# A change to a kernel

A Trainium2 kernel in raw Bass for eight cores. Each change is traced through the code before it is run; then its result is given, and at the end why.

## The inputs

From the reference program:

~~~python
kernel_name = 'mk_flamingo_gated_d1_seqx_r4_c58f4e'
~~~

The reference program's inputs, by name, type and shape, before any split over the cores:

~~~text
x: float32 [4, 1024, 256]
ctx_1024: float32 [4, 77, 256]
mask_BxS2_ff1: float32 [4, 77]
g_xattn: float32 [1]
g_ffn: float32 [1]
L0_xattn_wq: float32 [256, 256]
L0_xattn_wk: float32 [256, 256]
L0_xattn_wv: float32 [256, 256]
L0_xattn_ln_gamma: float32 [256]
L0_xattn_ln_beta: float32 [256]
L0_xattn_dense_w: float32 [256, 256]
L0_xattn_dense_b: float32 [256]
L0_ffn_wqkv: float32 [2, 256, 1536]
L0_ffn_q_scale: float32 [2, 64]
L0_ffn_k_scale: float32 [2, 64]
L0_ffn_wo: float32 [2, 512, 256]
L0_ffn_ln_g: float32 [2, 256]
L0_ffn_ln_b: float32 [2, 256]
L0_ffn_w1: float32 [2, 256, 1364]
L0_ffn_b1: float32 [2, 1364]
L0_ffn_w2: float32 [2, 682, 256]
L0_ffn_b2: float32 [2, 256]
~~~

## The kernel

This version passes the check below. Parts that the changes do not touch are left out, as marked.

~~~python
from contextlib import ExitStack
import numpy as np
import concourse.bass as bass
from concourse import mybir
from concourse.alu_op_type import AluOpType as ALU
ACT = mybir.ActivationFunctionType
AX = mybir.AxisListType
F32 = mybir.dt.float32
BF16 = mybir.dt.bfloat16
F32R = mybir.dt.float32r
P = 128
D = 256
DC = D // P
NB, S = 4, 1024
CTX = 77
LAYERS = 2
# ... lines 17 to 22 left out
H, HD = 8, 64
INNER = H * HD
# ... lines 25 to 32 left out
T = 6
# ... lines 34 to 40 left out
XG = 2
NXG = QT // XG
W1_PIECES = 4
YG = 2
NYG = T // YG
def position_tables(first_token):
    half = np.arange(0, HD, 2, dtype=np.float32)
# ... lines 48 to 53 left out
    scale = (base[None, :] ** power[:, None]).astype(np.float32)
    scale = np.concatenate([scale, scale], -1)
# ... lines 56 to 78 left out
COL_W = COL["b1"] + LAYERS * 2 * NM
def program(nc, ctx_in, x_seq, x_own, xw_in, dw, rows_in, cols_in, kv_rows_in, wqkv, wo, w1, w2,
            tables_in, masks_in, blocks_in, ident_in, out):
    ctx = ExitStack()
    with ctx:
        place = {"": -(-nc.sbuf_base // 64) * 64}
        def sb(name, shape, dt=F32, over=None, skip=0):
            words = int(np.prod(shape[1:])) * (2 if dt == BF16 else 4) // 4
            place[name] = place[over] + 4 * skip if over else place[""]
            if not over:
                place[""] += -(-words * 4 // 32) * 32
            return nc.alloc_sbuf_tensor_at(name, shape, dt, offset=place[name])
# ... lines 91 to 94 left out
        state = sb("state", [P, T, D])
        x1 = sb("x1", [P, T, D])
        ident = sb("ident", [P, P])
        identb = sb("identb", [P, P], BF16)
        rows = sb("rows", [P, ROW_W])
        cols = sb("cols", [P, COL_W])
        tanh_g = sb("tanh_g", [P, 2])
# ... lines 102 to 116 left out
        tab = sb("tab", [P, LAYERS, T, 2, 2, HD])
        mask_sb = sb("mask_sb", [P, 2, 2, P], BF16)
        XW = T * P + 2
        xT = sb("xT", [P, 2, DC, XW], F32R)
        probs = sb("probs", [P, 2, 4, 2 * P])
        pT = sb("pT", [P, 2, 4, 2, P])
        kH = sb("kH", [P, HP, T, P], F32R)
        spare = sb("spare", [P, HP * T * P])
# ... lines 125 to 131 stand in the diff
        qS = sb("qS", [P, 2, HP, P], F32R)
        negmax = sb("negmax", [P, 2, H])
        rowmax = sb("rowmax", [P, 2, H])
        lsum = sb("lsum", [P, 2, H])
        linv = sb("linv", [P, H])
        linv_wide = sb("linv_wide", [P, INNER], over="spare")
        oraw = sb("oraw", [P, HP, P], over="spare", skip=INNER)
# ... lines 139 to 150 left out
        hid = sb("hid", [P, NM, NMAX], over="values", skip=INNER)
        hidl = sb("hidl", [P, NM, NMAX], F32R, over="hid")
        hidh = sb("hidh", [P, NM, NMAX], F32R, over="probs")
        gel = sb("gel", [P, 2, NMAX], over="probs", skip=NM * NMAX)
        minus_half = sb("minus_half", [P, 8])
        ones = sb("ones", [P, P])
        ps = [ctx.enter_context(nc.psum_tensor(f"ps{i}", [P, 512], F32)) for i in range(8)]
# ... lines 158 to 165 stand in the diff
        cmv = sb("cmv", [CTX, 2, 2])
        cve = sb("cve", [CTX, 2])
        crs = sb("crs", [CTX, 2])
        xq = sb("xq", [P, QT, D], over="kL")
        xT_all = sb("xT_all", [P, DC, S], over="probs")
        qn = sb("qn", [P, 2 * XG, D], over="onorm")
        qTs = sb("qTs", [P, DC, QT, P], over="values")
# ... lines 173 to 177 left out
        ctx_sb = sb("ctx_sb", [CTX, D], over="kH", skip=3328)
# ... lines 179 to 183 left out
        st_of, mv_of, ve_of, rs_of, nm_of = (
# ... lines 185 to 187 left out
        d_ctx, d_xw, d_rows, d_cols, d_own, d_dense, d_blocks, d_small, d_attn_w, d_output_w, d_tab, d_ffn_w, d_out = sems(
            "d_ctx d_xw d_rows d_cols d_own d_dense d_blocks d_small d_attn_w d_output_w d_tab d_ffn_w d_out")
        d_xq = [sem(f"d_xq{k}") for k in range(NXG)]
        d_xkv = sem("d_xkv")
        d_kv_rows = sem("d_kv_rows")
        d_ident = sem("d_ident")
        d_tab1 = sem("d_tab1")
        d_shifted = [sem(f"d_shifted{t}") for t in range(T)]
        consts_set, vp_ones, column_zeroed, tanh_done, folded, tab_ready = sems(
            "consts_set vp_ones column_zeroed tanh_done folded tab_ready")
        attn_hi, attn_lo, attn_lo_pool, w1_rounded, w1_split, w2_rounded, w2_split = sems(
            "attn_hi attn_lo attn_lo_pool w1_rounded w1_split w2_rounded w2_split")
        ctxT_ps, ctxT_ready, means_set, weights_mean, wq_centred, ctx_projected, ctx_stats, ctx_moments, ctx_var, ctx_rstd, ctx_normed, ctx_features = sems(
            "ctxT_ps ctxT_ready means_set weights_mean wq_centred ctx_projected ctx_stats ctx_moments ctx_var ctx_rstd ctx_normed ctx_features")
        key_values_ps, key_values_ready = sems("key_values_ps key_values_ready")
        st_done, mv_done, ve_done, rs_done, std_inverted, normed = (
# ... lines 204 to 206 left out
        beta_added, xT_ps, xT_ready, queries_ps, xqT_ps, relu_ready, qprime_ready, attended, dense_b_set = sems(
            "beta_added xT_ps xT_ready queries_ps xqT_ps relu_ready qprime_ready attended dense_b_set")
        z_sums_ready, z_ready, att_ready, attT_ps, attT_ready, dense_done, y_centred, x1_ready, x_ready = sems(
            "z_sums_ready z_ready att_ready attT_ps attT_ready dense_done y_centred x1_ready x_ready")
        halo_normed, ones_set, x1_gated, tab1_ready = sems("halo_normed ones_set x1_gated tab1_ready")
        hT_ps, hT_ready, hTlo_ready, v_proj, k_proj, q_proj, v_ready = sems(
            "hT_ps hT_ready hTlo_ready v_proj k_proj q_proj v_ready")
        k_squared, k_summed, k_clipped, k_inverted = sems("k_squared k_summed k_clipped k_inverted")
        q_squared, q_summed, q_clipped, q_inverted = sems("q_squared q_summed q_clipped q_inverted")
# ... lines 216 to 238 left out
        def row(name, width, at=0, parts=P):
            return rows[0:parts, ROW[name] + at:ROW[name] + at + width]
        def col(name, at=0, width=1, parts=P):
            return cols[0:parts, COL[name] + at:COL[name] + at + width]
# ... lines 243 to 245 left out
            return ps[5] if t else ps[0]
        def kT_bank(t):
# ... lines 248 to 253 stand in the diff
            return ps[4 + k % 2]
        def xqT_bank(k):
# ... lines 256 to 275 left out
        def _(sp):
            x_view = x_seq.rearrange("(a i m) d -> i a m d", i=2, m=QT)
            def load_x(k):
                for i in range(2):
                    sp.dma_start(xq[i * P // 2:(i + 1) * P // 2, k * XG:(k + 1) * XG, :], x_view[i, :, k * XG:(k + 1) * XG, :])\
                      .then_inc(d_xq[k], 16)
# ... lines 282 to 298 stand in the diff
                sp.dma_start(wo_in, wo[l].rearrange("(c p) n -> p c n", p=P)).then_inc(d_output_w, 16)
            def load_ffn_weights(l):
                sp.dma_start(w1_in, w1[l].rearrange("(c p) n -> p c n", p=P)).then_inc(d_ffn_w, 16)
                sp.dma_start(w2_in[0:MC, 0:NM - 1, :], w2[l][0:MC * (NM - 1), :].rearrange("(m p) n -> p m n", p=MC))\
                  .then_inc(d_ffn_w, 16)
                sp.dma_start(w2_in[0:MW[-1], NM - 1, :], w2[l][MC * (NM - 1):HID, :]).then_inc(d_ffn_w, 16)
            def load_shifted(l, t):
                half = slice(P, D)
                sp.wait_ge(x_attn, q_before(l, t) + 1)
                if l:
                    sp.wait_ge(hn_ready, q_before(l - 1, t) + 1)
                sp.dma_start(shifted[1:P - 1, t, :], state[0:P - 2, t, half]).then_inc(d_shifted[t], 16)
# ... lines 311 to 316 stand in the diff
            sp.dma_start(tab[:, 1, :, :, :, :], tables_in).then_inc(d_tab1, 16)
            for l in range(LAYERS):
                for t in range(1, T):
                    load_shifted(l, t)
                    if t == T - 3 and l + 1 < LAYERS:
                        sp.wait_ge(q_proj, q_before(l, T - 1) + 1)
                        load_qkv_weights(l + 1)
                if l + 1 < LAYERS:
                    load_output_weights(l + 1)
                    sp.wait_ge(x_ready, T + OWN * (l + 1))
                    load_ffn_weights(l + 1)
            out_view = out.rearrange("(w p) d -> p w d", p=P)
            for t in range(1, T):
                sp.wait_ge(summed_out, t)
                sp.dma_start(out_view[:, t - 1, :], x1[:, t, :]).then_inc(d_out, 16)
            sp.wait_ge(d_out, 16 * OWN)
        @block.gpsimd
        def _(pool):
# ... lines 335 to 337 left out
            pool.memset(f32(xT[:, 1, 1, 0:1]), 0.0).then_inc(column_zeroed, 1)
            pool.memset(minus_half[:, :], -0.5).then_inc(consts_set, 1)
            pool.wait_ge(consts_set, 1)
            def inverse_std(t, k, done):
                pool.wait_ge(ve_done[t], k + 1)
                pool.tensor_tensor(rs_of[t, k][:, :], ve_of[t, k][:, :], minus_half[:, 0:NORM_TILES[t][0]], ALU.pow)\
                    .then_inc(done, 1)
            def rstd_and_shift(t, k):
                inverse_std(t, k, std_inverted[t])
# ... lines 347 to 377 stand in the diff
                invert_norms(t, q_before(l, t), 1, q_clipped, q_inverted)
            def rotate_keys(l, t):
# ... lines 380 to 382 left out
                src = khat[:, :].rearrange("p (h d) -> p h d", h=H)
                pool.tensor_tensor(rot[:, 1, 0, :].rearrange("p (h d) -> p h d", h=H), src,
# ... lines 385 to 387 left out
                for a in range(2):
                    ins = pool.tensor_tensor(
                        dst[:, :, 1 - a, :], src[:, :, a, :],
                        tab[:, l, t:t + 1, 1, 1, a * 32:a * 32 + 32].to_broadcast((P, H, 32)), ALU.mult)
                ins.then_inc(k_prod, 1)
            def split_w1(l, piece, pieces):
                width = DC * 2 * HID // pieces
                part = slice(piece * width, (piece + 1) * width)
# ... lines 396 to 412 left out
            def group_rstd(l, g):
                n = len(GROUPS[g])
                pool.wait_ge(ffn_var, l * NG + g + 1)
                pool.tensor_tensor(frs[:, 0:n], fve[:, 0:n], minus_half[:, 0:n], ALU.pow).then_inc(ffn_rstd, 1)
# ... lines 417 to 420 left out
            def add_b2(l, g):
                for t in GROUPS[g]:
# ... lines 423 to 425 left out
                    pool.tensor_tensor(state[:, t, :], state[:, t, :], row("b2", D, l * D), ALU.add).then_inc(b2_added, 1)
            def split_hid(l, g):
                width = len(GROUPS[g]) * P
                for m in range(NM):
                    pool.wait_ge(hid_hi, (l * NG + g) * NM + m + 1)
# ... lines 431 to 449 stand in the diff
                for t in range(1, T):
                    if t == T - 1:
                        group_rstd(l, 0)
                    if t > 1 or l:
# ... lines 454 to 463 stand in the diff
                    if t == 4:
                        split_w2(l)
# ... lines 466 to 478 left out
        def _(act):
            def copy_ctxT():
                act.wait_ge(ctxT_ps, 1)
                act.activation(ctxT[:, :, 0:CTX], ps[6][:, 0:D].rearrange("p (c t) -> p c t", c=DC)[:, :, 0:CTX],
                               ACT.Copy).then_inc(ctxT_ready, 1)
            def normalise(t, k, src, dst):
                for j in range(NORM_TILES[t][0]):
                    act.wait_ge(rs_done[t], k + 1)
                    act.activation(dst(j), src(j), ACT.Identity, bias=nm_of[t, k][:, j:j + 1],
                                   scale=rs_of[t, k][:, j:j + 1]).then_inc(normed[t], 1)
            def x_in(k):
                act.wait_ge(xT_ps, k + 1)
                act.activation(xT_all[:, :, k * XG * P:(k + 1) * XG * P], xT_bank(k)[:, :].rearrange("p (c t) -> p c t", c=DC),
                               ACT.Copy).then_inc(xT_ready, 1)
            def q_in(k):
                normalise("lnq", k, lambda j: ps[k][:, j * D:(j + 1) * D], lambda j: qn[:, k % 2 * XG + j, :])
            def q_out(k):
                act.wait_ge(xqT_ps, k + 1)
                act.wait_ge(d_cols, 16)
                for c in range(DC):
                    act.activation(qTs[:, c, k * XG:(k + 1) * XG, :],
                                   xqT_bank(k)[:, c * D:(c + 1) * D].rearrange("p (j t) -> p j t", j=XG),
                                   ACT.Relu, bias=col("q_beta", c), scale=col("q_gamma", c)).then_inc(relu_ready, 1)
            def round_attn(l):
                act.wait_ge(d_attn_w, (l + 1) * 16)
                for loaded, hi, _ in attn_parts()[0:3]:
                    act.activation(hi, loaded, ACT.Copy).then_inc(attn_hi, 1)
            def round_output(l):
                act.wait_ge(d_output_w, (l + 1) * 16)
# ... lines 508 to 527 stand in the diff
                act.wait_ge(attT_ps, n + 1)
                act.activation(attT[:, :, 4 * n:4 * n + 4, :],
                               att_bank(n)[:, :].rearrange("p (h i a) -> p i h a", h=4, i=2), ACT.Copy).then_inc(attT_ready, 1)
            def inner_input(k):
                for j in range(YG):
                    t = k * YG + j
# ... lines 534 to 547 stand in the diff
                act.wait_ge(k_summed, n)
                act.wait_ge(k_proj, n + 1)
                act.activation(sq[:, 0, :], k_bank(t)[:, :], ACT.Square).then_inc(k_squared, 1)
            def square_q(l, t):
                n = q_before(l, t)
                act.wait_ge(q_summed, n)
                act.wait_ge(q_prod, n + 1)
                act.activation(sq[:, 1, :], ps[4][:, :], ACT.Square).then_inc(q_squared, 1)
            def copy_v(l, t):
                act.wait_ge(v_proj, kv_before(l, t) + 1)
                act.activation(values[:, value_slot(l, t), :], v_bank(t)[:, :], ACT.Copy).then_inc(v_ready, 1)
            def round_q(l, t):
                act.wait_ge(qT_ps, q_before(l, t) + 1)
                act.activation(qS[:, 0, :, :], ps[4][:, :].rearrange("p (h t) -> p h t", h=HP), ACT.Copy).then_inc(q_hi, 1)
            def round_k(l, t):
                act.wait_ge(kT_ps, kv_before(l, t) + 1)
                act.activation(kH[:, :, t, :], kT_bank(t)[:, :].rearrange("p (h t) -> p h t", h=HP), ACT.Copy)\
                   .then_inc(k_hi, 1)
            def exps(l, t, a):
                n = q_before(l, t)
                act.wait_ge(pT_ps, 2 * n)
                for i in range(4):
                    h = 4 * a + 2 * (i % 2) + i // 2
                    act.wait_ge(bias_ready, 4 * n + 2 * a + i // 2 + 1)
                    act.activation(probs[:, a, i, :], ps[2 * a + i // 2][:, (i % 2) * D:(i % 2 + 1) * D], ACT.Exp,
                                   scale=rn[:, t % 2, H + h:H + h + 1], bias=negmax[:, t % 2, h:h + 1],
                                   accum_out=lsum[:, t % 2, h:h + 1]).then_inc(exped, 1)
            def copy_pT(l, t, a):
# ... lines 576 to 578 left out
                for i in range(2):
                    ins = act.activation(pT[:, a, 2 * i:2 * i + 2, :, :],
                                         ps[2 * a + i][:, :].rearrange("p (h b q) -> p h b q", h=2, b=2), ACT.Copy)
                ins.then_inc((pTA_ready, pTB_ready)[a], 1)
            def copy_o(l, t):
# ... lines 584 to 586 left out
                act.activation(oraw[:, :, :], ps[7][:, :].rearrange("p (h t) -> p h t", h=HP), ACT.Copy).then_inc(o_copied, 1)
            def step(l, t):
                if t > 1:
                    copy_o(l, t - 1)
                exps(l, t, 0)
                square_k(l, t + 1)
# ... lines 593 to 598 stand in the diff
                round_q(l, t + 1)
                round_k(l, t + 1)
                if t + 2 < T:
                    copy_v(l, t + 2)
            def copy_hnT(l, g):
                act.wait_ge(expanded, (l * NG + g) * 2 * NM)
                for c in range(DC):
                    act.wait_ge(hnT_ps, (l * NG + g) * DC + (DC if g == 0 else c + 1))
                    act.activation(hnT[:, c, 0:group_width(g)], hnT_bank(g, c), ACT.Identity,
                                   bias=col("ln", l * 2 * DC + DC + c), scale=col("ln", l * 2 * DC + c)).then_inc(hnT_ready, 1)
            def gelu(l, g, m):
                act.wait_ge(expanded, (l * NG + g) * 2 * NM + 2 * m + (2 if g == 0 else 1))
                act.wait_ge(hid_ready, (l * NG + g) * NM + (m - 1 if m else 0))
                act.activation(gel[0:MW[m], m % 2, 0:group_width(g)], hidden_bank(g, m, 0)[0:MW[m]], ACT.Gelu,
                               bias=col("b1", l * 2 * NM + NM + m, parts=MW[m])).then_inc(gelu_ready, 1)
            act.preload_act_table_set("natural_log_exp_and_others")
# ... lines 615 to 639 stand in the diff
                copy_hnT(l, 0)
                exps(l, T - 1, 0)
# ... lines 642 to 663 left out
        def _(pe):
# ... lines 665 to 670 left out
            def transposes_context():
                pe.wait_ge(d_ident, 16)
                pe.wait_ge(d_ctx, 16)
                for c in range(DC):
                    mm = pe.transpose(ps[6][:, c * P:c * P + CTX], ctx_sb[:, c * P:(c + 1) * P], ident[0:CTX, 0:CTX])
                mm.then_inc(ctxT_ps, 1)
# ... lines 677 to 686 left out
            def project_context():
                pe.wait_ge(ctxT_ready, 1)
                pe.wait_ge(d_xkv, 16)
                for c in range(DC):
                    mm = pe.matmul(ps[6][0:CTX, :], ctxT[:, c, 0:CTX], xw[:, c, D:3 * D], start=(c == 0), stop=(c == DC - 1))
                mm.then_inc(ctx_projected, 1)
            def key_values():
                pe.wait_ge(ctx_features, 2)
                for c in range(DC):
                    mm = pe.matmul(ps[6][:, c * KVC:(c + 1) * KVC], kp[:, c * P:(c + 1) * P], vp[:, c, :],
                                   start=True, stop=True)
                mm.then_inc(key_values_ps, 1)
            def queries(k):
                pe.wait_ge(wq_centred, 1)
                pe.wait_ge(xT_ready, k + 1)
                for j in range(XG):
                    for c in range(DC):
                        mm = pe.matmul(ps[k][:, j * D:(j + 1) * D], xT_all[:, c, (k * XG + j) * P:(k * XG + j + 1) * P],
                                       wq_c[:, c, :], start=(c == 0), stop=(c == DC - 1))
                mm.then_inc(queries_ps, 1)
            def transposes_q(k):
                pe.wait_ge(*((relu_ready, DC * (k - 1)) if k > 1 else (xT_ready, k + XG + 1)))
                for j in range(XG):
                    pe.wait_ge(normed["lnq"], XG * k + j + 1)
                    for c in range(DC):
                        mm = pe.transpose(xqT_bank(k)[:, c * D + j * P:c * D + (j + 1) * P],
                                          qn[:, k % 2 * XG + j, c * P:(c + 1) * P], ident[:, :])
                mm.then_inc(xqT_ps, 1)
# ... lines 715 to 730 left out
            def set_dense_b(k):
                pe.wait_ge(d_rows, 16)
                for t in range(k * YG, (k + 1) * YG):
                    pe.matmul(y_bank(t), ident[:, :], row("dense_b", D), start=(t % YG == 0), stop=False)
            def dense():
                heads = P // ROWS_OF_HEAD
                pe.wait_ge(d_dense, 16)
                for t in range(T):
                    pe.wait_ge(attT_ready, t // 2 + 1)
                    for c in range(DC):
                        mm = pe.matmul(y_bank(t),
                                       attT[:, c, t * heads:(t + 1) * heads, :].rearrange("p h a -> p (h a)"),
                                       dw_sb[:, c, :], start=False, stop=(c == DC - 1 and t % YG == YG - 1))
# ... lines 744 to 761 stand in the diff
            transposes_q(3)
            attend(1)
# ... lines 764 to 772 left out
            def transpose_h(l, t, after, count):
                pe.wait_ge(x_ready, inputs_ready(l, t))
# ... lines 775 to 781 stand in the diff
                for c in range(DC):
                    at = t * P + 1 - c
                    for n, (a, b) in enumerate(HALF_SPLIT):
                        mm = pe.matmul(bank[:, :], xT[:, a, c, at:at + P], wqkv_s[b][:, c, i * INNER:(i + 1) * INNER],
                                       start=(c == n == 0), stop=(c == DC - 1 and n == 2))
                mm.then_inc(done, 1)
# ... lines 788 to 799 left out
            def transpose_q(l, t):
                pe.wait_ge(q_prod, q_before(l, t) + 1)
                pe.wait_ge(q_squared, q_before(l, t) + 1)
                transpose_rotated(l, 0, ps[4], qT_ps)
# ... lines 804 to 909 left out
            def contract(l, g, j):
                t = GROUPS[g][j]
                for m in range(NM):
                    pe.wait_ge(hid_lo, (l * NG + g) * NM + m + 1)
                    for k, (a, b) in enumerate(HALF_SPLIT):
                        mm = pe.matmul(output_bank(t), (hidh, hidl)[a][0:MW[m], m, j * P:(j + 1) * P],
# ... lines 916 to 932 stand in the diff
                for t in range(1, T - 1):
# ... lines 934 to 991 left out
        def _(dve):
# ... lines 993 to 1023 left out
            def context_stats():
                dve.wait_ge(ctx_projected, 1)
                for i in range(2):
                    dve.bn_stats(cst[:, i, :], ps[6][0:CTX, i * D:(i + 1) * D]).then_inc(ctx_stats, 1)
                dve.wait_ge(ctx_stats, 2)
                for i in range(2):
                    dve.bn_aggr(cmv[:, i, :], cst[:, i, :]).then_inc(ctx_moments, 1)
                dve.wait_ge(ctx_moments, 2)
                dve.tensor_scalar(cve[:, :], cmv[:, :, 1], EPS6, None, ALU.add).then_inc(ctx_var, 1)
            def context_centred():
                dve.wait_ge(d_kv_rows, 16)
                for i in range(2):
                    dve.scalar_tensor_tensor(out=kvh[:, i, :], in0=ps[6][0:CTX, i * D:(i + 1) * D], scalar=cmv[:, i, 0:1],
                                             in1=kv_rows[:, 0, :], op0=ALU.subtract, op1=ALU.mult).then_inc(ctx_normed, 1)
            def context_features():
                dve.wait_ge(ctx_rstd, 1)
                dve.wait_ge(ctx_normed, 2)
                for i in range(2):
                    dve.scalar_tensor_tensor(out=kvh[:, i, :], in0=kvh[:, i, :], scalar=crs[:, i:i + 1],
                                             in1=kv_rows[:, 1, :], op0=ALU.mult, op1=ALU.add).then_inc(ctx_normed, 1)
                dve.wait_ge(d_cols, 16)
                dve.wait_ge(ctx_normed, 4)
                dve.tensor_scalar(kp[:, :], kvh[:, 0, :], 0.0, EPS6, ALU.max, ALU.add).then_inc(ctx_normed, 1)
                em = col("mask", parts=CTX)
                dve.wait_ge(vp_ones, 1)
                dve.tensor_scalar(vp[:, :, 0:P], kvh[:, 1, :].rearrange("p (c e) -> p c e", c=DC), em, None, ALU.mult)\
                   .then_inc(ctx_features, 1)
                dve.wait_ge(ctx_normed, 5)
                dve.tensor_scalar(kp[:, :], kp[:, :], em, None, ALU.mult).then_inc(ctx_features, 1)
            def mask_key_values():
                dve.wait_ge(key_values_ps, 1)
                dve.wait_ge(d_blocks, 16)
                dve.tensor_tensor(kvs[:, :, :], ps[6][:, 0:DC * KVC].rearrange("p (c n) -> p c n", c=DC),
                                  blocks[:, :, :], ALU.mult).then_inc(key_values_ready, 1)
            def add_eps(k):
                dve.wait_ge(relu_ready, DC * (k + 1))
                part = qTs[:, :, XG * k:XG * (k + 1), :]
                dve.tensor_scalar(part, part, EPS6, None, ALU.add).then_inc(qprime_ready, 1)
            def divide(k):
# ... lines 1063 to 1069 left out
                part = zinv[:, XG * k:XG * (k + 1), :]
                dve.reciprocal(part, part).then_inc(z_ready, 1)
                dve.wait_ge(z_ready, k + 1)
                for j in range(XG):
                    n = XG * k + j
                    dve.tensor_tensor(
# ... lines 1076 to 1078 left out
                        ALU.mult).then_inc(att_ready, 1)
            def y_stats(k):
                dve.wait_ge(dense_done, (k + 1) * YG)
                stats("lno", k, lambda j: y_bank(k * YG + j), EPS6)
            def centre(k):
                for j in range(YG):
                    t = k * YG + j
# ... lines 1086 to 1092 stand in the diff
                    t = k * YG + j
                    dve.scalar_tensor_tensor(out=x1[:, t, :], in0=x1[:, t, :], scalar=rs_of["lno", k][:, j:j + 1],
                                             in1=state[:, t, :], op0=ALU.mult, op1=ALU.add).then_inc(x1_ready, 1)
                dve.wait_ge(x1_ready, (k + 1) * YG)
                stats("lnf", k, lambda j: x1[:, k * YG + j, :], EPS5)
            def scale_tables():
                dve.wait_ge(d_tab, 16)
                for i in range(2):
                    scale = row("qk_scale", HD, i * HD).unsqueeze(1)
                    for a in range(2):
                        ins = dve.tensor_tensor(tab[:, 0, :, i, a, :], tab[:, 0, :, i, a, :],
                                                scale.to_broadcast((P, T, HD)), ALU.mult)
                ins.then_inc(tab_ready, 1)
# ... lines 1106 to 1138 stand in the diff
                dve.wait_ge(on_ready, n + 1)
                dve.tensor_copy(oT[:, 0, :, :], onorm[:, :, :]).then_inc(oT_ready, 1)
                dve.wait_ge(oT_ready, n + 1)
                dve.tensor_tensor(oT[:, 1, :, :], onorm[:, :, :], f32(oT[:, 0, :, :]), ALU.subtract).then_inc(oTlo_ready, 1)
# ... lines 1143 to 1154 stand in the diff
                sum_squares(l, q_before(l, t), 1, q_squared, q_summed, q_clipped)
            def rotate(l, t, i, src, done):
                dve.tensor_tensor(rot[:, i, 0, :].rearrange("p (h d) -> p h d", h=H), src.rearrange("p (h d) -> p h d", h=H),
                                  tab[:, l, t:t + 1, i, 0, :].to_broadcast((P, H, HD)), ALU.mult)
                dst = rot[:, i, 1, :].rearrange("p (h a e) -> p h a e", h=H, a=2)
                src = src.rearrange("p (h a e) -> p h a e", h=H, a=2)
                for a in range(2):
                    ins = dve.tensor_tensor(
                        dst[:, :, 1 - a, :], src[:, :, a, :],
                        tab[:, l, t:t + 1, i, 1, a * 32:a * 32 + 32].to_broadcast((P, H, 32)), ALU.mult)
# ... lines 1165 to 1172 stand in the diff
            def rotate_halo_keys():
                dve.wait_ge(khat_ready, 1)
                rotate(0, 0, 1, khat[:, :], k_prod)
            def normalise_keys(l, t):
                n = kv_before(l, t)
                dve.wait_ge(k_inverted, n + 1)
                dve.wait_ge(k_prod, n)
                dve.tensor_tensor(khat[:, :].rearrange("p (h d) -> p h d", h=H),
                                  k_bank(t)[:, :].rearrange("p (h d) -> p h d", h=H),
                                  rn[:, t % 2, 0:H].unsqueeze(2).to_broadcast((P, H, HD)), ALU.mult).then_inc(khat_ready, 1)
            def split_q(l, t):
                dve.wait_ge(q_hi, q_before(l, t) + 1)
                dve.tensor_tensor(qS[:, 1, :, :], ps[4][:, :].rearrange("p (h t) -> p h t", h=HP), f32(qS[:, 0, :, :]),
                                  ALU.subtract).then_inc(q_lo, 1)
# ... lines 1187 to 1226 left out
            def group_var(l, g):
# ... lines 1228 to 1232 left out
                dve.tensor_scalar(fve[:, 0:n], fmv[:, 0:n, 1], EPS5, None, ALU.add).then_inc(ffn_var, 1)
            def group_apply(l, g):
# ... lines 1235 to 1237 left out
                for j, t in enumerate(GROUPS[g]):
                    dve.tensor_scalar(hn[:, j, 0:P], state[:, t, 0:P], fmv[:, j, 0:1], frs[:, j:j + 1],
                                      ALU.subtract, ALU.mult)
                    dve.tensor_scalar(hn[:, j, P:D], shifted[:, t, :], fmv[:, j, 0:1], frs[:, j:j + 1],
                                      ALU.subtract, ALU.mult).then_inc(hn_ready, 1)
            def step(l, t):
# ... lines 1244 to 1246 left out
                row_max(l, t, 1)
                if t == T - 2:
# ... lines 1249 to 1254 stand in the diff
                rotate_queries(l, t + 1)
                if t > 1:
                    add_to_state(l, t - 1)
                sum_q(l, t + 1)
# ... lines 1259 to 1283 left out
            def add_output(l, t):
                n = q_before(l, t)
                if l + 1 < LAYERS:
                    dve.wait_ge(b2_added, n + 1)
                    dve.wait_ge(contracted, n + 1)
                    dve.tensor_tensor(state[:, t, :], output_bank(t), state[:, t, :], ALU.add).then_inc(x_ready, 1)
                else:
                    dve.wait_ge(x1_gated, t)
                    dve.wait_ge(contracted, n + 1)
                    dve.scalar_tensor_tensor(out=x1[:, t, :], in0=output_bank(t), scalar=tanh_g[:, 1:2],
                                             in1=x1[:, t, :], op0=ALU.mult, op1=ALU.add).then_inc(summed_out, 1)
            def gate_state(l, t):
                dve.wait_ge(b2_added, q_before(l, t) + 1)
                dve.scalar_tensor_tensor(out=x1[:, t, :], in0=state[:, t, :], scalar=tanh_g[:, 1:2], in1=x1[:, t, :],
                                         op0=ALU.mult, op1=ALU.add).then_inc(x1_gated, 1)
            def split_attn(l, i):
                loaded, hi, lo = attn_parts()[i]
                dve.wait_ge(attn_hi, 4 * l + i + 1)
# ... lines 1302 to 1328 stand in the diff
                    step(l, t)
                t = T - 1
# ... lines 1331 to 1382 left out
def kernel(x, ctx_1024, mask_BxS2_ff1, g_xattn, g_ffn, L0_xattn_wq, L0_xattn_wk, L0_xattn_wv, L0_xattn_ln_gamma,
# ... lines 1384 to 1403 left out
    for core in range(NCORES):
# ... lines 1405 to 1410 left out
        xw = np.concatenate([by_head(np.asarray(w)) for w in (L0_xattn_wq, L0_xattn_wk, L0_xattn_wv)], 1)
        gamma_h, beta_h = by_head(gamma), by_head(beta)
        halo = np.full((P, 1), 1.0 if second else 0.0, np.float32)
# ... lines 1414 to 1433 left out
~~~

## The check

Each version is built for the chip and then run in the instruction-level simulator with its race detector on. The run must end, and the outputs must be finite and agree with the reference within bounds. A version can fail by a data race, a semaphore race, a deadlock, NaN or inf, wrong values, a read of memory that it has not written, or a refusal by the build. The simulator fills memory that was never written with NaN and refuses most reads of bytes that still belong to an earlier tile. The race detector takes semaphore waits and drains, with what follows from them, as order. Queue order serves between TensorE's matmuls and transposes, except in the row-tile case below; on another engine it does not order a compute instruction's write after an earlier compute instruction's read, whatever the distance. It also counts as data races, when nothing orders them, two engines on one PSUM bank and 32-partition quadrant, reads included; two matmuls from different row tiles of one tiling mode into one bank and quadrant; and two Pool instructions in which different Q7 cores both read or both write the same 16 partitions, the cores being counted from each operand's start partition. A wait on an engine's compute instruction covers its earlier compute instructions. Most reads of SBUF or PSUM bytes last written under another tensor's name are refused, padding included.

## Change 1, to the kernel above

~~~diff
--- before.py
+++ after.py
@@ -125,7 +125,7 @@
         kL = sb("kL", [P, HP, T, P], F32R)
         values = sb("values", [P, T, INNER])
         sq = sb("sq", [P, 2, INNER])
-        ssum = sb("ssum", [P, 2 * H])
+        ssum = sb("ssum", [P, 2, 2 * H])
         rn = sb("rn", [P, 2, 2 * H])
         khat = sb("khat", [P, INNER])
         rot = sb("rot", [P, 2, 2, INNER])
@@ -158,8 +158,8 @@
         xw = sb("xw", [P, DC, 3 * D], over="kH", skip=3840)
         dw_sb = sb("dw_sb", [P, DC, D], over="kH", skip=5376)
         kv_rows = sb("kv_rows", [CTX, 2, D], over="kL", skip=QT * D)
-        gT = sb("gT", [P, D], over="sq")
-        bT = sb("bT", [P, D], over="sq", skip=D)
+        gT = sb("gT", [P, D], over="values", skip=(T - 1) * INNER)
+        bT = sb("bT", [P, D], over="values", skip=(T - 1) * INNER + D)
         blocks = sb("blocks", [P, DC, KVC], over="kL", skip=QT * D + 2 * D)
         kvs = sb("kvs", [P, DC, KVC], over="sq", skip=2 * D)
         cst = sb("cst", [CTX, 2, 6])
@@ -248,6 +248,8 @@
             return ps[5] if t else ps[2]
         def v_bank(t):
             return ps[6] if t else ps[1]
+        def hT_bank(t):
+            return ps[6] if t else ps[1]
         def linv_bank(t):
             return ps[4] if t + 1 < T else ps[5]
         def xT_bank(k):
@@ -282,17 +284,18 @@
             load_x(0)
             sp.dma_start(ident[:, :], ident_in).then_inc(d_ident, 16)
             sp.dma_start(xw[:, :, 0:D], xw_in[:, :, 0:D]).then_inc(d_xw, 16)
+            sp.dma_start(ctx_sb[:, :], ctx_in).then_inc(d_ctx, 16)
             load_x(1)
-            sp.dma_start(ctx_sb[:, :], ctx_in).then_inc(d_ctx, 16)
+            sp.dma_start(xw[:, :, D:3 * D], xw_in[:, :, D:3 * D]).then_inc(d_xkv, 16)
+            sp.dma_start(kv_rows[:, :, :], kv_rows_in.partition_broadcast(CTX)).then_inc(d_kv_rows, 16)
+            sp.dma_start(cols[:, :], cols_in).then_inc(d_cols, 16)
             load_x(2)
-            sp.dma_start(xw[:, :, D:3 * D], xw_in[:, :, D:3 * D]).then_inc(d_xkv, 16)
             load_x(3)
-            sp.dma_start(cols[:, :], cols_in).then_inc(d_cols, 16)
-            sp.dma_start(kv_rows[:, :, :], kv_rows_in.partition_broadcast(CTX)).then_inc(d_kv_rows, 16)
             sp.dma_start(blocks[:, :, :], blocks_in).then_inc(d_blocks, 16)
             sp.dma_start(rows[:, :], rows_in.partition_broadcast(P)).then_inc(d_rows, 16)
             sp.dma_start(dw_sb[:, :, :], dw.rearrange("(c p) n -> p c n", p=P)).then_inc(d_dense, 16)
-            sp.dma_start(state[:, :, :], x_own.rearrange("(w p) d -> p w d", p=P)).then_inc(d_own, 16)
+            def load_own():
+                sp.dma_start(state[:, :, :], x_own.rearrange("(w p) d -> p w d", p=P)).then_inc(d_own, 16)
             def load_qkv_weights(l):
                 sp.dma_start(wqkv_in, wqkv[l].rearrange("(c p) n -> p c n", p=P)).then_inc(d_attn_w, 16)
             def load_output_weights(l):
@@ -311,6 +314,7 @@
                 sp.dma_start(shifted[P - 1:P, t, :], state[P - 2:P - 1, t, half]).then_inc(d_shifted[t], 16)
                 sp.dma_start(shifted[0:1, t, :], state[P - 1:P, t - 1, half]).then_inc(d_shifted[t], 16)
             load_qkv_weights(0)
+            load_own()
             sp.dma_start(tab[:, 0, :, :, :, :], tables_in).then_inc(d_tab, 16)
             load_output_weights(0)
             load_ffn_weights(0)
@@ -347,31 +351,49 @@
                 pool.wait_ge(std_inverted[t], k + 1)
                 pool.tensor_tensor(nm_of[t, k][:, :], nm_of[t, k][:, :], rs_of[t, k][:, :], ALU.mult)\
                     .then_inc(rs_done[t], 1)
+            pool.wait_ge(ctx_var, 1)
+            pool.tensor_tensor(crs[:, :], cve[:, :], minus_half[0:CTX, 0:2], ALU.pow).then_inc(ctx_rstd, 1)
             rstd_and_shift("lnq", 0)
             rstd_and_shift("lnq", 1)
-            pool.wait_ge(ctx_var, 1)
-            pool.tensor_tensor(crs[:, :], cve[:, :], minus_half[0:CTX, 0:2], ALU.pow).then_inc(ctx_rstd, 1)
             rstd_and_shift("lnq", 2)
             rstd_and_shift("lnq", 3)
-            pool.wait_ge(folded, 1)
-            pool.wait_ge(d_own, 16)
-            for t in range(T):
-                pool.tensor_tensor(state[:, t, :], state[:, t, :], bT[:, :], ALU.add).then_inc(beta_added, 1)
+            def add_beta(tiles):
+                pool.wait_ge(folded, 1)
+                pool.wait_ge(d_own, 16)
+                for t in tiles:
+                    pool.tensor_tensor(state[:, t, :], state[:, t, :], bT[:, :], ALU.add).then_inc(beta_added, 1)
+            def scale_tables(l, tiles, done):
+                pool.wait_ge((d_tab, d_tab1)[l], 16)
+                pool.wait_ge(d_rows, 16)
+                for i in range(2):
+                    part = tab[:, l, tiles, i, :, :]
+                    scale = row("qk_scale", HD, (l * 2 + i) * HD).unsqueeze(1).unsqueeze(1)
+                    ins = pool.tensor_tensor(part, part, scale.to_broadcast((P, tiles.stop - tiles.start, 2, HD)), ALU.mult)
+                ins.then_inc(done, 1)
             def split_attn(l, which):
                 for i in which:
                     loaded, hi, lo = attn_parts()[i]
                     pool.wait_ge(attn_hi, 4 * l + i + 1)
                     pool.tensor_tensor(lo, loaded, f32(hi), ALU.subtract).then_inc(attn_lo_pool, 1)
-            split_attn(0, (2, 1, 0))
+            split_attn(0, (1,))
+            add_beta((0, 1))
+            split_attn(0, (0,))
             inverse_std("lno", 0, rs_done["lno"])
+            scale_tables(0, slice(0, 2), tab_ready)
+            inverse_std("lnf", 0, std_inverted["lnf"])
+            pool.wait_ge(std_inverted["lnf"], 1)
+            pool.wait_ge(d_cols, 16)
+            pool.tensor_tensor(rs_of["lnf", 0][:, 0:1], rs_of["lnf", 0][:, 0:1], col("halo"), ALU.mult).then_inc(halo_normed, 1)
+            pool.wait_ge(halo_normed, 1)
+            pool.tensor_tensor(nm_of["lnf", 0][:, :], nm_of["lnf", 0][:, :], rs_of["lnf", 0][:, :], ALU.mult)\
+                .then_inc(rs_done["lnf"], 1)
             inverse_std("lno", 1, rs_done["lno"])
-            rstd_and_shift("lnf", 0)
-            inverse_std("lno", 2, rs_done["lno"])
-            rstd_and_shift("lnf", 1)
+            add_beta((2, 3))
+            split_attn(0, (2,))
             def invert_norms(t, n, half, clipped, inverted):
                 c = slice(half * H, half * H + H)
                 pool.wait_ge(clipped, n + 1)
-                pool.tensor_tensor(rn[:, t % 2, c], ssum[:, c], minus_half[:, 0:H], ALU.pow).then_inc(inverted, 1)
+                pool.tensor_tensor(rn[:, t % 2, c], ssum[:, n % 2, c], minus_half[:, 0:H], ALU.pow).then_inc(inverted, 1)
             def invert_k(l, t):
                 invert_norms(t, kv_before(l, t), 0, k_clipped, k_inverted)
             def invert_q(l, t):
@@ -431,19 +453,9 @@
                     pool.tensor_tensor(hidl[0:MW[m], m, 0:width], hid[0:MW[m], m, 0:width],
                                        f32(hidh[0:MW[m], m, 0:width]), ALU.subtract).then_inc(hid_lo, 1)
             invert_k(0, 0)
-            rstd_and_shift("lnf", 2)
             invert_k(0, 1)
-            split_attn(0, (3,))
+            rstd_and_shift("lnf", 1)
             pool.wait_ge(ones_set, 1)
-            pool.wait_ge(tab_ready, 1)
-            def scale_tables(l):
-                pool.wait_ge(d_tab1, 16)
-                for i in range(2):
-                    scale = row("qk_scale", HD, (l * 2 + i) * HD).unsqueeze(1)
-                    for a in range(2):
-                        ins = pool.tensor_tensor(tab[:, l, :, i, a, :], tab[:, l, :, i, a, :],
-                                                 scale.to_broadcast((P, T, HD)), ALU.mult)
-                ins.then_inc(tab1_ready, 1)
             for l in range(LAYERS):
                 if l:
                     pool.wait_ge(tab1_ready, 1)
@@ -454,10 +466,14 @@
                         invert_k(l, t)
                     rotate_keys(l, t)
                     invert_q(l, t)
-                    if l and t == 1:
+                    if t == 1:
+                        if l == 0:
+                            scale_tables(0, slice(2, T), tab_ready)
+                            add_beta((4, 5))
+                            inverse_std("lno", 2, rs_done["lno"])
+                            rstd_and_shift("lnf", 2)
+                            scale_tables(1, slice(0, T), tab1_ready)
                         split_attn(l, (3,))
-                    if l == 0 and t == 1:
-                        scale_tables(1)
                     if t in (2, 3):
                         split_w1(l, 2 * t - 4, W1_PIECES)
                         split_w1(l, 2 * t - 3, W1_PIECES)
@@ -508,20 +524,20 @@
                 for loaded, hi, _ in attn_parts()[3:4]:
                     act.activation(hi, loaded, ACT.Copy).then_inc(attn_hi, 1)
             x_in(0)
+            copy_ctxT()
             x_in(1)
-            copy_ctxT()
+            q_in(0)
             x_in(2)
-            q_in(0)
-            x_in(3)
             q_in(1)
             q_out(0)
+            x_in(3)
             q_in(2)
             q_out(1)
+            act.wait_ge(d_rows, 16)
+            act.activation(tanh_g[:, :], row("gates", 2), ACT.Tanh).then_inc(tanh_done, 1)
             q_in(3)
             q_out(2)
             q_out(3)
-            act.wait_ge(d_rows, 16)
-            act.activation(tanh_g[:, :], row("gates", 2), ACT.Tanh).then_inc(tanh_done, 1)
             round_attn(0)
             round_output(0)
             for n in range(XHN // 4):
@@ -534,14 +550,10 @@
                     act.wait_ge(rs_done["lnf"], k + 1)
                     ins = act.activation(state[:, t, :], x1[:, t, :], ACT.Identity, bias=nm_of["lnf", k][:, j:j + 1],
                                          scale=rs_of["lnf", k][:, j:j + 1])
-                    if t == 0:
-                        ins.then_inc(halo_normed, 1)
-                        act.wait_ge(halo_normed, 1)
-                        ins = act.activation(state[:, t, :], state[:, t, :], ACT.Copy, scale=col("halo"))
                     ins.then_inc(x_ready, 1)
             def copy_hT(l, t):
                 act.wait_ge(hT_ps, kv_before(l, t) + 1)
-                act.activation(xT[:, 0, :, 1 + t * P:1 + (t + 1) * P], ps[6][:, 0:D].rearrange("p (c t) -> p c t", c=DC),
+                act.activation(xT[:, 0, :, 1 + t * P:1 + (t + 1) * P], hT_bank(t)[:, 0:D].rearrange("p (c t) -> p c t", c=DC),
                                ACT.Copy).then_inc(hT_ready, 1)
             def square_k(l, t):
                 n = kv_before(l, t)
@@ -593,6 +605,8 @@
                 exps(l, t, 1)
                 copy_pT(l, t, 0)
                 copy_pT(l, t, 1)
+                if l == 0 and t == 1:
+                    inner_input(2)
                 square_q(l, t + 1)
                 if t + 2 < T:
                     copy_hT(l, t + 2)
@@ -615,25 +629,26 @@
             inner_input(0)
             copy_hT(0, 0)
             copy_hT(0, 1)
-            act.wait_ge(y_centred, T)
             square_k(0, 0)
+            square_k(0, 1)
+            square_q(0, 1)
+            round_q(0, 1)
             inner_input(1)
+            copy_v(0, 0)
+            copy_v(0, 1)
+            round_k(0, 0)
+            copy_hT(0, 2)
+            round_k(0, 1)
+            copy_v(0, 2)
             for l in range(LAYERS):
                 if l:
                     act.preload_act_table_set("natural_log_exp_and_others")
-                square_k(l, 1)
-                if l == 0:
-                    inner_input(2)
-                    copy_v(l, 0)
-                copy_v(l, 1)
-                if l == 0:
-                    round_k(l, 0)
-                square_q(l, 1)
-                if l == 0:
-                    copy_hT(l, 2)
-                round_q(l, 1)
-                round_k(l, 1)
-                copy_v(l, 2)
+                    square_k(l, 1)
+                    copy_v(l, 1)
+                    square_q(l, 1)
+                    round_q(l, 1)
+                    round_k(l, 1)
+                    copy_v(l, 2)
                 for t in range(1, T - 1):
                     step(l, t)
                 copy_o(l, T - 2)
@@ -744,18 +759,18 @@
                     mm.then_inc(dense_done, 1)
             transposes_x(0)
             mean_of_weights()
+            transposes_context()
             transposes_x(1)
-            transposes_context()
             queries(0)
+            project_context()
+            queries(1)
             transposes_x(2)
-            queries(1)
+            transposes_q(0)
+            queries(2)
             transposes_x(3)
-            project_context()
-            queries(2)
-            transposes_q(0)
+            key_values()
+            transposes_q(1)
             queries(3)
-            transposes_q(1)
-            key_values()
             transposes_q(2)
             pe.wait_ge(key_values_ready, 1)
             attend(0)
@@ -775,7 +790,7 @@
                 if count:
                     pe.wait_ge(after, count)
                 for c in range(DC):
-                    mm = pe.transpose(ps[6][:, c * P:(c + 1) * P], state[:, t, c * P:(c + 1) * P], ident[:, :])
+                    mm = pe.transpose(hT_bank(t)[:, c * P:(c + 1) * P], state[:, t, c * P:(c + 1) * P], ident[:, :])
                 mm.then_inc(hT_ps, 1)
             def project(l, t, i, bank, done):
                 pe.wait_ge(hTlo_ready, kv_before(l, t) + 1)
@@ -916,17 +931,18 @@
                                        w2_s[b][0:MW[m], m, :], start=(m == k == 0), stop=(m == NM - 1 and k == 2))
                 mm.then_inc(contracted, 1)
             transpose_h(0, 0, None, 0)
-            transpose_h(0, 1, hTlo_ready, 1)
-            pe.wait_ge(attn_lo_pool, 3)
+            transpose_h(0, 1, None, 0)
+            pe.wait_ge(attn_lo_pool, 1)
             project_k(0, 0)
             project_k(0, 1)
-            pe.wait_ge(y_centred, T)
+            pe.wait_ge(attn_lo_pool, 2)
             project_q(0, 1)
+            pe.wait_ge(attn_lo_pool, 3)
             project_v(0, 0)
+            transpose_q(0, 1)
             project_v(0, 1)
             transpose_k(0, 0)
             transpose_h(0, 2, v_ready, kv_before(0, 1) + 1)
-            transpose_q(0, 1)
             transpose_k(0, 1)
             project_v(0, 2)
             for l in range(LAYERS):
@@ -1086,7 +1102,7 @@
                     dve.scalar_tensor_tensor(out=x1[:, t, :], in0=y_bank(t), scalar=mv_of["lno", k][:, j, 0:1], in1=gT[:, :],
                                              op0=ALU.subtract, op1=ALU.mult).then_inc(y_centred, 1)
             def residual(k):
-                dve.wait_ge(beta_added, T)
+                dve.wait_ge(beta_added, (k + 1) * YG)
                 dve.wait_ge(rs_done["lno"], k + 1)
                 dve.wait_ge(y_centred, (k + 1) * YG)
                 for j in range(YG):
@@ -1106,33 +1122,32 @@
             x_stats(0)
             centre_weights()
             x_stats(1)
+            context_stats()
             q_stats(0)
+            context_centred()
             q_stats(1)
-            context_stats()
+            context_features()
             x_stats(2)
             q_stats(2)
-            context_centred()
+            mask_key_values()
+            add_eps(0)
             x_stats(3)
-            context_features()
+            add_eps(1)
             q_stats(3)
-            add_eps(0)
-            mask_key_values()
-            add_eps(1)
+            divide(0)
             add_eps(2)
-            divide(0)
+            divide(1)
             add_eps(3)
-            divide(1)
             dve.wait_ge(tanh_done, 1)
             dve.tensor_scalar(gT[:, :], row("gamma", D), tanh_g[:, 0:1], None, ALU.mult)
             dve.tensor_scalar(bT[:, :], row("beta", D), tanh_g[:, 0:1], None, ALU.mult).then_inc(folded, 1)
             divide(2)
             divide(3)
-            scale_tables()
             def split_hT(l, t):
                 n = kv_before(l, t)
                 dve.wait_ge(hT_ready, n + 1)
                 part = slice(1 + t * P, 1 + (t + 1) * P)
-                dve.tensor_tensor(xT[:, 1, :, part], ps[6][:, 0:D].rearrange("p (c t) -> p c t", c=DC),
+                dve.tensor_tensor(xT[:, 1, :, part], hT_bank(t)[:, 0:D].rearrange("p (c t) -> p c t", c=DC),
                                   f32(xT[:, 0, :, part]), ALU.subtract).then_inc(hTlo_ready, 1)
             def split_oT(l, t):
                 n = q_before(l, t)
@@ -1143,12 +1158,13 @@
             def sum_squares(l, n, half, squared, summed, clipped):
                 c = slice(half * H, half * H + H)
                 dve.wait_ge(squared, n + 1)
-                dve.tensor_reduce(ssum[:, c], sq[:, half, :].rearrange("p (h d) -> p h d", h=H), AX.X, ALU.add)\
+                if n > 1:
+                    dve.wait_ge((k_inverted, q_inverted)[half], n - 1)
+                part = ssum[:, n % 2, c]
+                dve.tensor_reduce(part, sq[:, half, :].rearrange("p (h d) -> p h d", h=H), AX.X, ALU.add)\
                    .then_inc(summed, 1)
                 dve.wait_ge(summed, n + 1)
-                dve.wait_ge((k_inverted, q_inverted)[half], n)
-                dve.tensor_scalar(ssum[:, c], ssum[:, c], 1e-24, (1.0, 1.0 / 64.0)[half], ALU.max, ALU.mult)\
-                   .then_inc(clipped, 1)
+                dve.tensor_scalar(part, part, 1e-24, (1.0, 1.0 / 64.0)[half], ALU.max, ALU.mult).then_inc(clipped, 1)
             def sum_k(l, t):
                 sum_squares(l, kv_before(l, t), 0, k_squared, k_summed, k_clipped)
             def sum_q(l, t):
@@ -1165,8 +1181,7 @@
                 ins.then_inc(done, 1)
             def rotate_queries(l, t):
                 n = q_before(l, t)
-                if l:
-                    dve.wait_ge(tab1_ready, 1)
+                dve.wait_ge(*((tab1_ready, 1) if l else (tab_ready, min(t, 2))))
                 dve.wait_ge(q_proj, n + 1)
                 dve.wait_ge(qT_ps, n)
                 rotate(l, t, 0, ps[4][:, :], q_prod)
@@ -1249,6 +1264,8 @@
                     tile_stats(l, 0, (0, 1))
                     group_var(l, 0)
                 sum_k(l, t + 1)
+                if l == 0 and t == 1:
+                    residual(2)
                 if t > 1:
                     split_oT(l, t - 1)
                 normalise_keys(l, t + 1)
@@ -1302,27 +1319,26 @@
                 dve.tensor_tensor(lo, loaded, f32(hi), ALU.subtract).then_inc(attn_lo, 1)
             y_stats(0)
             centre(0)
+            residual(0)
             y_stats(1)
-            residual(0)
             centre(1)
-            y_stats(2)
             dve.wait_ge(column_zeroed, 1)
             split_hT(0, 0)
+            split_hT(0, 1)
             residual(1)
-            split_hT(0, 1)
-            centre(2)
             sum_k(0, 0)
-            residual(2)
+            sum_k(0, 1)
+            rotate_queries(0, 1)
             normalise_keys(0, 0)
-            sum_k(0, 1)
             rotate_halo_keys()
             normalise_keys(0, 1)
-            rotate_queries(0, 1)
+            sum_q(0, 1)
             split_k(0, 0)
-            sum_q(0, 1)
+            split_q(0, 1)
             split_hT(0, 2)
-            split_q(0, 1)
+            y_stats(2)
             split_k(0, 1)
+            centre(2)
             for l in range(LAYERS):
                 last = l + 1 == LAYERS
                 for t in range(1, T - 1):
~~~

### Trace

1. Inventory, in diff order.
 - `ssum` gets two slots (16 more words per partition).
 - `gT`/`bT` move from `sq` to `values` words 2560..3071.
 - `hT_bank`: ps[1] for tile 0, else ps[6].
 - SP: `ctx_sb`, the xw remainder, `kv_rows`, `cols` go earlier; `state` goes after the qkv weights.
 - Pool: `crs` pow first; `add_beta` and `scale_tables` split into pieces; split order 1, 0, 2; halo folded into the lnf scale; `invert_norms` reads `ssum[:, n % 2, c]`; lno/lnf group 2 move into l=0, t=1.
 - ACT, PE and DVE: front end reordered, `y_centred` waits removed, group 2 of the norm moved into step(0,1).

2. Space and aliasing. `qTs` takes 2*8*128 = 2048 words of `values`, so it ends at 2048, below 2560. `kvs` stays at `sq` word 512. The removed ACT wait `act.wait_ge(y_centred, T)` guarded `gT` in `sq[:, 0, :]`; those bytes no longer hold `gT` or `bT`, so `square_k(0,0)` loses nothing. `hid` and `hidl`, written later, also overlay `values`, from word 512.

3. Does `copy_v` overwrite `gT`/`bT` while they are live? The last `gT` read is `centre(2)`, the last `bT` read is `add_beta((4, 5))`. ACT writes tiles 0, 1, 2 in the prologue and tile 3 only at the end of step(0,1), after `inner_input(2)`. That waits `rs_done["lnf"]` >= 3, which Pool raises after `add_beta((4, 5))` and after the statistics of `residual(2)`, which follow `centre(2)`. So tiles 3 to 5 are ordered after both reads. `value_slot` is left out; the printed lines show no use of slot 5 for tiles 0 to 2.

4. Context path, as a possible deadlock. Pool waits `ctx_var` before `rstd_and_shift("lnq", 0)`. PE runs `queries(0)`, then `project_context`; it needs `ctxT_ready`, raised by ACT right after `x_in(0)`, and `d_xkv`, whose DMA has no compute wait. DVE runs `context_stats` before `q_stats(0)`, so `ctx_var` arrives independently of lnq. `context_features` waits `ctx_rstd`, Pool's first new result. No cycle.

5. Query loop. `transposes_q(0)` waits `xT_ready` 3: ACT reaches `x_in(2)` after `q_in(0)`, fed by `q_stats(0)`. `q_stats(2)` needs `queries(2)`, which PE issues after `transposes_q(0)`. `add_eps(1)` needs `relu_ready` 4, from `q_out(1)` after `q_in(2)`; that needs only `q_stats(2)`, earlier on DVE. `transposes_q(1)` needs `xT_ready` 4, from `x_in(3)` after `q_out(0)`. `divide(0)` needs `attend(0)`, behind `transposes_q(2)`, whose inputs are `q_in(2)` and `relu_ready` 2. `divide(1)` needs `transposes_q(3)`, hence `q_in(3)` and `q_stats(3)`, which precedes it. The qn slot 0 rewrite by `q_in(2)` follows `q_out(0)`, which waited `xqT_ps` 1. All advance; the waits inside `attend` are left out.

6. Weight halves. Pool splits parts 1, 0, 2, raising `attn_lo_pool` to 1, 2, 3. PE waits 1 before `project_k`, 2 before `project_q(0, 1)`, 3 before `project_v`. This matches if the parts are q, k, v; the Pool order and the three waits agree with that reading.

7. Halo. rs column 0 is multiplied by `col("halo")` after `std_inverted["lnf"]` >= 1, and nm after `halo_normed` >= 1. Tile 0 becomes halo*(rs*x1 + nm*rs), equal to the old two-pass value. Later `rstd_and_shift("lnf", 1)` waits 2, so the counts stay consistent.

8. Tables: is a scaled table read without a wait? `rotate_queries(0, 1)` waits `tab_ready` 1 and DVE then runs `rotate_halo_keys`, covering tiles 0 and 1. Pool's `rotate_keys(0, 1)` follows khat from `normalise_keys(0, 1)`, issued after that wait, assuming its unseen lines wait khat. For tile 2, khat comes from `normalise_keys(0, 2)`, which follows `residual(2)` in step(0,1). `residual(2)` waits `beta_added` 6, raised by Pool after `scale_tables(0, slice(2, T), ...)`. A wait on an engine's compute instruction covers its earlier compute instructions, so the chain closes. The operands have three free dims and start at partition 0.

9. Prologue cycle check.
 - DVE: `residual(0)` needs `beta_added` 2 and lno 1, both before Pool's lnf 0. `residual(1)` needs 4 and lno 2, before `invert_k(0, 0)`.
 - `sum_k(0, 1)` needs `square_k(0, 1)`, which waits `k_summed` 1 only.
 - `transpose_q(0, 1)` needs `q_prod` and `q_squared`, neither behind it.
 - `transpose_h(0, 2)` waits `v_ready` 2; ACT passes `inner_input(1)` once Pool does lnf 1 after `invert_k(0, 1)`, then copies v.
 - `split_k(0, 0)` follows `round_k(0, 0)`; `split_hT(0, 2)` follows `copy_hT(0, 2)`. No cycle.

10. Step(0,1). Pool after `invert_q(0, 1)` raises `beta_added` to 6 and lno to 3, then waits for the lnf statistics. DVE reaches `residual(2)` after `sum_k(0, 2)`; `k_inverted` >= 1 already holds. `normalise_keys(0, 2)` needs `invert_k(0, 2)`, which Pool does at t=2, after lnf 2, which depends only on `residual(2)`. ACT's `inner_input(2)` comes after the copies of pT, which need nothing from group 2. `x_ready` 5 is first needed for tile 4, in step 2.

11. `ssum`. Call n writes slot n%2, last used by n-2, and waits inverted >= n-1, exactly n-2's pow. For n = 0 and 1 the slots are fresh. The rn slot of t is rewritten after the DVE or ACT readers of t-2.

12. PSUM. Tile 0 goes through ps[1]; `project_v(0, 0)` overwrites it after `hTlo_ready`, so after both readers. ps[6] for tile 1 is reused for v under `hTlo_ready` 2, then for tile 2 under `v_ready` 2. The open point is y group 2, which `y_stats(2)` and `centre(2)` now read late, with PE already having written ps[0], ps[1], ps[2], ps[4], ps[5], ps[6]; step(0,1) scores follow `split_k(0, 1)` into ps[0..3]. `y_bank` is left out. On ps[7] the read is safe, since head outputs need `row_max`, after `centre(2)` on DVE. The Trainium skill's PSUM page says an overlap of two engines on a bank and quadrant is an error, so another choice would be a race; similarly ps[1] must not be y group 1. The printed lines establish neither collision.

13. Weighing: every printed dependency closes, with no fault shown. The riskiest new access is the late y group 2 read against PE's reuse of banks, and its bank is unseen; the riskiest shown one is `bT` inside `values`, closed by `act.wait_ge(rs_done["lnf"], k + 1)` in `inner_input(2)`. The forecast is a pass, with a PSUM race as the main alternative.

Verdict before the run: it passes the check (chance of passing: 66 in 100).

### Result

The version passed the check. It also gave the right result on a Trainium2 chip.

## Why change 1 passed

A near version failed with a data race:

~~~text
RaceCondition: Single-core race (core 0)
WRITE(ssum_75) without proper synchronization with prior op READ(ssum_75) which is Pool instruction #34, but this WRITE is only synchronized with Pool instructions through #32.
Prior Instruction I-345 :  PL TensorTensor wait:S[k_clipped]>=1 out=[dt.float32@rn_76_set:[[32, 128], [1, 8]]] in=[dt.float32@ssum_75_set:[[16, 128], [1, 8]], dt.float32@minus_half_101_set:[[8, 128], [1, 8]]] op=AluOpType.pow  update:S[k_inverted]++1
[cut]
~~~

From that version to this one:

~~~diff
--- before.py
+++ after.py
@@ -126,5 +126,5 @@
         values = sb("values", [P, T, INNER])
         sq = sb("sq", [P, 2, INNER])
-        ssum = sb("ssum", [P, 2 * H])
+        ssum = sb("ssum", [P, 2, 2 * H])
         rn = sb("rn", [P, 2, 2 * H])
         khat = sb("khat", [P, INNER])
@@ -394,5 +394,5 @@
                 c = slice(half * H, half * H + H)
                 pool.wait_ge(clipped, n + 1)
-                pool.tensor_tensor(rn[:, t % 2, c], ssum[:, c], minus_half[:, 0:H], ALU.pow).then_inc(inverted, 1)
+                pool.tensor_tensor(rn[:, t % 2, c], ssum[:, n % 2, c], minus_half[:, 0:H], ALU.pow).then_inc(inverted, 1)
             def invert_k(l, t):
                 invert_norms(t, kv_before(l, t), 0, k_clipped, k_inverted)
@@ -1159,10 +1159,11 @@
                 c = slice(half * H, half * H + H)
                 dve.wait_ge(squared, n + 1)
-                dve.tensor_reduce(ssum[:, c], sq[:, half, :].rearrange("p (h d) -> p h d", h=H), AX.X, ALU.add)\
+                if n > 1:
+                    dve.wait_ge((k_inverted, q_inverted)[half], n - 1)
+                part = ssum[:, n % 2, c]
+                dve.tensor_reduce(part, sq[:, half, :].rearrange("p (h d) -> p h d", h=H), AX.X, ALU.add)\
                    .then_inc(summed, 1)
                 dve.wait_ge(summed, n + 1)
-                dve.wait_ge((k_inverted, q_inverted)[half], n)
-                dve.tensor_scalar(ssum[:, c], ssum[:, c], 1e-24, (1.0, 1.0 / 64.0)[half], ALU.max, ALU.mult)\
-                   .then_inc(clipped, 1)
+                dve.tensor_scalar(part, part, 1e-24, (1.0, 1.0 / 64.0)[half], ALU.max, ALU.mult).then_inc(clipped, 1)
             def sum_k(l, t):
                 sum_squares(l, kv_before(l, t), 0, k_squared, k_summed, k_clipped)
~~~

The change issues `sum_k(0, 1)` directly after `sum_k(0, 0)` on DVE, ahead of `normalise_keys(0, 0)`. Previously that normalisation stood between them, and its `dve.wait_ge(k_inverted, n + 1)` made the Pool's first pow on `ssum` finish before the second sum wrote `ssum`.

The near version has the new order but one slot. Its `tensor_reduce` into `ssum[:, c]` comes before the wait on `k_inverted`; that wait guards only the later `tensor_scalar`. The message names the earlier read: a Pool pow with `wait:S[k_clipped]>=1` that increments `k_inverted`, which is `invert_k(0, 0)`. The write is ordered only through Pool #32, while the read is #34. The part shown does not print the writer; it is the reduce of `sum_k(0, 1)`, the only later write of those eight columns that no wait on `k_inverted` precedes on DVE.

Here n = 0 uses slot 0 and n = 1 uses slot 1, through `part = ssum[:, n % 2, c]`, and the pow reads `ssum[:, n % 2, c]`. From n = 2 on, `dve.wait_ge((k_inverted, q_inverted)[half], n - 1)` precedes the reduce: count n - 1 covers the pow of n - 2, the last reader of that slot.

The deciding rule, that a write must be ordered after another engine's earlier read, comes from the message.

The trace in hindsight. The forecast was right, and step 11 closes the decisive buffer: fresh slots for n = 0 and 1, then a wait for the pow of n - 2.

Step 9 is false in "which waits `k_summed` 1 only": `square_k(0, 1)` also has `act.wait_ge(k_proj, n + 1)`, that is `k_proj` >= 2. PE raises it in `project_k(0, 1)`, so no cycle follows.

Step 6 assumes the parts are q, k, v; step 12 leaves `y_bank` open; steps 3, 5 and 8 lean on left-out `value_slot`, `attend` and `rotate_keys` lines. The simulator pass settles these doubts for the checker's run, including the late `y_stats(2)` and `centre(2)` reads; the chip run gave the right result.

To carry over. When a reorder moves a second writer of a shared buffer ahead of an instruction whose wait used to cover the other engine's read, check that a wait for that read precedes the first write of the reused slot, not only a later one.
